# A change to a kernel

A Trainium2 kernel in raw Bass. Each change is traced through the code before it is run; then its result is given, and at the end why.

## The inputs

From the reference program:

~~~python
kernel_name = 'mk_metaformer_d2_conv_nhwc768_r4_f30307'
~~~

The reference program's inputs, by name, type and shape:

~~~text
x: float32 [4, 32, 32, 192]
L0_conv_qkv_w: float32 [576, 192]
L0_conv_qkv_b: float32 [576]
L0_conv_proj_w: float32 [192, 192]
L0_conv_proj_b: float32 [192]
L0_conv_rel_pos_h: float32 [63, 16]
L0_conv_rel_pos_w: float32 [63, 16]
L0_ffn_gate_w: float32 [8, 192]
L0_ffn_gate_bank: float32 [8, 192, 384]
L0_ffn_up_bank: float32 [8, 192, 384]
L0_ffn_down_bank: float32 [8, 384, 192]
L1_conv_qkv_w: float32 [576, 192]
L1_conv_qkv_b: float32 [576]
L1_conv_proj_w: float32 [192, 192]
L1_conv_proj_b: float32 [192]
L1_conv_rel_pos_h: float32 [63, 16]
L1_conv_rel_pos_w: float32 [63, 16]
L1_ffn_ln1_g: float32 [192]
L1_ffn_ln1_b: float32 [192]
L1_ffn_in_w: float32 [576, 192]
L1_ffn_in_b: float32 [576]
L1_ffn_out_w: float32 [192, 192]
L1_ffn_out_b: float32 [192]
L1_ffn_mlp_w1: float32 [192, 768]
L1_ffn_mlp_b1: float32 [768]
L1_ffn_mlp_w2: float32 [768, 192]
L1_ffn_mlp_b2: float32 [192]
L1_ffn_ln2_g: float32 [192]
L1_ffn_ln2_b: float32 [192]
L1_ffn_gate_w: float32 [4, 192]
L1_ffn_gate_b: float32 [4]
L1_ffn_exp_w1: float32 [4, 192, 768]
L1_ffn_exp_b1: float32 [4, 768]
L1_ffn_exp_w2: float32 [4, 768, 192]
L1_ffn_exp_b2: float32 [4, 192]
~~~

## The kernel

This version passes the check below. Parts that the changes do not touch are left out, as marked.

~~~python
from contextlib import ExitStack
import numpy as np
import concourse.bass as bass
from concourse import mybir
F32 = mybir.dt.float32
F16 = mybir.dt.float16
U32 = mybir.dt.uint32
ALU = mybir.AluOpType
ACT = mybir.ActivationFunctionType
AX = mybir.AxisListType
B, SIDE, C, NH, HD = 4, 32, 192, 12, 16
L = SIDE * SIDE
T = B * L
P = 128
TILES = T // P
CHUNK = 512
C0, C1 = P, C - P
# ... lines 18 to 30 left out
R_END = R_LOW + HD
QUARTERS = 4
def ts(i, n):
    return bass.ts(i, n)
class Pool:
    def __init__(self, nc, name):
        self.nc, self.name, self.stack, self.sems = nc, name, ExitStack(), []
    def __enter__(self):
        return self
    def __exit__(self, *what):
        if what[0] is None:
            nc, sems = self.nc, self.sems
            with nc.Block() as block:
                @block.sync
                def _(sp):
                    for s in sems:
                        sp.sem_clear(s)
        self.stack.close()
    def sb(self, name, width, dt=F32, parts=P):
        return self.stack.enter_context(self.nc.sbuf_tensor(f"{self.name}_{name}", [parts, width], dt))
    def ps(self, name, width=CHUNK):
        return self.stack.enter_context(self.nc.psum_tensor(f"{self.name}_{name}", [P, width], F32))
    def sem(self, name):
        s = self.stack.enter_context(self.nc.semaphore(f"{self.name}_{name}"))
        self.sems.append(s)
        return s
def linker(engine, sem):
    count = [0]
    def link(ins):
        count[0] += 1
        ins.then_inc(sem, 1)
        engine.wait_ge(sem, count[0])
    return link
def layer_norm(nc, name, src, eps, stats, turned_to, ident, gain=None, shift=None, parts=None, inner=None, direct=False):
    with Pool(nc, name) as m:
        mean, mdiff, vsum, var, std, rstd = (m.sb(n, TILES) for n in ("mean", "mdiff", "vsum", "var", "std", "rstd"))
        s_stats, s_chain, s_std = m.sem("stats"), m.sem("chain"), m.sem("std")
        s_norm, s_turned, s_evac = m.sem("norm"), m.sem("turned"), m.sem("evac")
        s_stored = m.sem("stored")
        s_hi, s_lo, s_f32 = m.sem("hi"), m.sem("lo"), m.sem("f32")
        nrm = [m.sb(f"nrm{u}", 4 * C) for u in range(2)]
        t0 = [m.ps(f"t0{u}") for u in range(2)]
        t1 = [m.ps(f"t1{u}") for u in range(2)]
# ... lines 74 to 201 left out
def qkv(nc, name, parts, vt, w, scratch, spare=None):
    rel = "rel_h" in w
    xa_hi, xa_lo, xb = parts
    W = 3 * C
# ... lines 206 to 208 left out
        raw_a, raw_b = m.sb("rawa", W), m.sb("rawb", W)
        ah, al = m.sb("ah", W, F16), m.sb("al", W, F16)
        bh, bl = m.sb("bh", W, F16), m.sb("bl", W, F16)
        bqk, bias, bv = m.sb("bqk", GROUPS), m.sb("bias", GROUPS), m.sb("bv", C)
        scale, gain = m.sb("scale", 1), m.sb("gain", 1)
        qt = [m.sb(f"qt{u}", CHUNK) for u in range(3)]
        high, low = m.sb("high", GROUPS * T, F16), m.sb("low", GROUPS * T, F16)
# ... lines 216 to 220 left out
        s_wh, s_wl, s_bias = m.sem("wh"), m.sem("wl"), m.sem("bias")
        s_qk, s_qt, s_hi, s_lo, s_st = m.sem("qk"), m.sem("qt"), m.sem("hi"), m.sem("lo"), m.sem("st")
# ... lines 223 to 279 left out
            def _(pool):
                pool.memset(bl[C1:P, :], 0.0).then_inc(s_zero, 1)
                pool.wait_ge(s_zero, 1)
                pool.memset(scale[0:GW, :], float(HD) ** -0.5).then_inc(s_init, 1)
                pool.memset(scale[GW:P, :], 1.0).then_inc(s_init, 1)
                pool.wait_ge(s_init, 2)
                for i, t in enumerate(th + tl if rel else ()):
                    pool.memset(t[GW:P, :], 0.0).then_inc(s_zero, 1)
                    pool.wait_ge(s_zero, i + 2)
# ... lines 289 to 432 left out
    half, first = qq // 4, qq % 4 * 4
    if k == 0:
        src = bank[:, :].rearrange("p (b s m) -> p b s m", b=B, s=2)
# ... lines 436 to 438 left out
        src = bank[:, :].rearrange("p (j n y) -> p n y j", j=4, y=QSIDE)
# ... lines 440 to 442 left out
def attention(nc, name, vt, rel, scratch, hot, ident16, by_pool, res, wo, bo, stats=None, room=None, spots=None, spare=None,
              ctx=None):
    with Pool(nc, name) as m:
# ... lines 446 to 449 left out
        RANK = 64 if rel else HD
# ... lines 451 to 467 left out
        past = by_pool["past"]
# ... lines 469 to 472 left out
        s_y, s_add, s_bn = m.sem("y"), m.sem("add"), m.sem("bn")
# ... lines 474 to 478 left out
        s_ones = m.sem("ones")
# ... lines 480 to 482 left out
        s_chain = m.sem("chain")
        s_m16, s_row, s_qm = m.sem("m16"), m.sem("maxrow"), m.sem("qamax")
        s_s, s_e, s_pv = m.sem("scores"), m.sem("exp"), m.sem("pv")
# ... lines 486 to 588 left out
        def score(pe, pair, u, h, kt, first=False):
# ... lines 590 to 612 left out
        def pe_pair(pe, turn, pair, u, skip=()):
# ... lines 614 to 890 left out
    def __init__(self, m, xt, w, experts, iota, bias=None, b2=None):
        self.xt, self.w, self.experts, self.bias, self.b2 = xt, w, experts, bias, b2
        self.iota = iota.unsqueeze(1).broadcast_to([P, 4, E8])
        self.gw = [m.sb("gw0", 32), m.sb("gw1", 32, parts=C1)]
        self.gb = m.sb("gb", experts) if bias is not None else None
        self.b2s = m.sb("b2", experts * C) if b2 is not None else None
        self.logits, self.value, self.comb, self.scaled = (
            m.sb(n, TILES * E8) for n in ("logits", "value", "comb", "scaled"))
        self.one = m.sb("one", TILES)
        self.few = m.sb("few", 4)
        self.key, self.val, self.top, self.picked, self.eq = (
            m.sb(n, 4 * E8) for n in ("key", "val", "top", "picked", "eq"))
        self.idx = m.sb("idx", 4 * E8, U32)
        self.s_gw, self.s_pad, self.s_begin = m.sem("gw"), m.sem("gwpad"), m.sem("begin")
        self.s_l, self.s_copy, self.s_turned = m.sem("logit"), m.sem("lcopy"), m.sem("lturned")
        self.s_read, self.s_exp, self.s_chain = m.sem("gread"), m.sem("gexp"), m.sem("gchain")
# ... lines 907 to 910 left out
    def cube(t):
        return t.rearrange("p (t e) -> p t e", e=E8)
# ... lines 913 to 917 left out
        for t, src in zip(self.gw, (self.w[0:C0, :], self.w[C0:C, :])):
# ... lines 919 to 943 left out
        link = linker(dve, self.s_begin)
        logits, value = self.cube(self.logits[:, :]), self.cube(self.value[:, :])
# ... lines 946 to 968 left out
        done = [0]
# ... lines 970 to 972 left out
        def link(ins):
            inc(ins)
            dve.wait_ge(self.s_chain, chunk * self.count + done[0])
        comb = self.cube(self.comb[:, ts(chunk, 4 * E8)])
        one = self.few[:, :]
        wide = one.unsqueeze(2).broadcast_to([P, 4, E8])
        top, picked, eq, idx, value = (self.cube(t[:, :]) for t in (
            self.top, self.picked, self.eq, self.idx, self.val))
        key = value if self.bias is None else self.cube(self.key[:, :])
# ... lines 982 to 991 left out
        def best():
            hold()
            for t in range(4):
                inc(dve.max(out=top[:, t, :], in_=key[:, t, :]))
            dve.wait_ge(self.s_chain, chunk * self.count + done[0])
# ... lines 997 to 1025 left out
W_SCALE = 64.0
def feed_forward(nc, name, parts, room, res, blocks, mt, w_up, w_down, ident, gate_bank=None, b_up=None, gate=None,
# ... lines 1028 to 1032 left out
    mats = (gate_bank, w_up) if gated else (w_up,)
    nm = len(mats)
    bw = mt * P
    hid = blocks * bw
    xa_hi, xa_lo, xb = parts
    assert per_turn * blocks * mt % ring == 0
    with Pool(nc, name) as m:
        ah = [m.sb(f"ah{i}", hid, F16) for i in range(nm)]
        al = [m.sb(f"al{i}", hid, F16) for i in range(nm)]
        bh = [m.sb(f"bh{i}", hid, F16) for i in range(nm)]
        bl = [m.sb(f"bl{i}", hid, F16) for i in range(nm)]
        raw_a = [[m.sb(f"ra{i}{r}", bw) for i in range(nm)] for r in range(2)]
        raw_b = [[m.sb(f"rb{i}{r}", bw) for i in range(nm)] for r in range(2)]
        dh, dl = (m.sb(n, blocks * mt * C, F16) for n in ("dh", "dl"))
        raw_d = [m.sb(f"rd{r}", mt * C) for r in range(2)]
        bu = m.sb("bu", blocks * mt) if b_up is not None else None
        bd = m.sb("bd", C) if b_down is not None else None
        hh, hl = ([t[:, u * mt * CHUNK:(u + 1) * mt * CHUNK] for u in range(2)] for t in room)
        h32 = m.sb("h32", 2 * CHUNK)
        s_buf = [m.sb(f"s{u}", CHUNK) for u in range(2)] if gated else None
        ups = [[m.ps(f"u{i}{k}") for i in range(nm)] for k in range(ring)]
        yps = [[m.ps(f"y{u}{k}") for k in range(2)] for u in range(2)]
        s_raw = [m.sem(f"raw{r}") for r in range(2)]
        s_wh, s_wl, s_b, s_zero = m.sem("wh"), m.sem("wl"), m.sem("b"), m.sem("zero")
        s_up, s_s, s_h32, s_hh, s_hl = (m.sem(n) for n in ("up", "s", "h32", "hh", "hl"))
        s_down, s_y, s_bias = m.sem("down"), m.sem("y"), m.sem("bias")
# ... lines 1059 to 1067 left out
        SPLITS = 2 * nm + 1
        def cut(blk):
            return slice(blk * bw, (blk + 1) * bw)
        with nc.Block() as block:
# ... lines 1072 to 1100 left out
            def _(pool):
                if gates:
                    gates.clear(pool)
                    pool.wait_ge(gates.s_pad, 2)
                for i, t in enumerate(bl):
                    pool.memset(t[C1:P, :], 0.0).then_inc(s_zero, 1)
                    pool.wait_ge(s_zero, i + 1)
# ... lines 1108 to 1156 left out
                def split_high(blk):
                    act.wait_ge(s_raw[blk % 2], 16 * (3 * nm + 1) * (blk // 2 + 1))
                    for i in range(nm):
                        for raw, high in ((raw_a, ah), (raw_b, bh)):
                            act.activation(high[i][:, cut(blk)], raw[blk % 2][i][:, :], ACT.Identity,
                                           scale=W_SCALE).then_inc(s_wh, 1)
                    act.activation(dh[:, blk * mt * C:(blk + 1) * mt * C], raw_d[blk % 2][:, :], ACT.Identity,
                                   scale=W_SCALE).then_inc(s_wh, 1)
                def high_part(it, c, blk, k):
                    n = unit(it, c, blk, k)
                    q = c * blocks + blk
                    if k == 0:
                        act.wait_ge(s_down, block_no(it, c, blk) + 1)
                    act.wait_ge(s_h32, n + (1 + ring))
                    i = (q * mt + k) % 2
                    act.activation(hh[q % 2][:, k * CHUNK:(k + 1) * CHUNK], h32[:, i * CHUNK:(i + 1) * CHUNK],
                                   ACT.Identity).then_inc(s_hh, 1)
# ... lines 1174 to 1213 left out
            def _(dve):
# ... lines 1215 to 1224 left out
                def low_part(it, c, blk, k):
                    n = unit(it, c, blk, k)
                    q = c * blocks + blk
                    i = (q * mt + k) % 2
                    dve.wait_ge(s_hh, n + (1 if gated else 1 + ring))
                    cols = slice(k * CHUNK, (k + 1) * CHUNK)
                    dve.tensor_tensor(hl[q % 2][:, cols], h32[:, i * CHUNK:(i + 1) * CHUNK], hh[q % 2][:, cols],
                                      ALU.subtract).then_inc(s_hl, 1)
# ... lines 1233 to 1288 left out
                if gates:
                    gates.begin(dve, yps[0], s_y)
                    dve.wait_ge(gates.s_exp, 1)
                if bd is not None:
                    dve.wait_ge(s_b, n_b * 16)
                    dve.tensor_tensor(res[:, :].rearrange("p (t f) -> p t f", t=TILES),
                                      res[:, :].rearrange("p (t f) -> p t f", t=TILES),
                                      bd[:, :].unsqueeze(1).broadcast_to([P, TILES, C]), ALU.add).then_inc(s_bias, 1)
                    dve.wait_ge(s_bias, 1)
                dve.sem_inc(s_hl, 2)
                run(dve, one_turn)
                if gated:
                    low_part(turns, *LAST_UNIT)
# ... lines 1302 to 1307 stand in the diff
        t0 = [m.ps(f"t0{u}") for u in range(2)]
        t1 = [m.ps(f"t1{u}") for u in range(2)]
        s_t, s_hi, s_lo = m.sem("turned"), m.sem("hi"), m.sem("lo")
        with nc.Block() as block:
            @block.tensor
            def _(pe):
                for n in range(TILES // 4):
                    if n >= 2:
                        pe.wait_ge(s_lo, 2 * n - 2)
                    for j in range(4):
                        t = 4 * n + j
                        pe.transpose(t0[n % 2][:, j * P:(j + 1) * P], src[:, t * C:t * C + C0], ident)
                        ins = pe.transpose(t1[n % 2][0:C1, j * P:(j + 1) * P], src[:, t * C + C0:(t + 1) * C], ident)
                    ins.then_inc(s_t, 1)
            @block.scalar
            def _(act):
                for n in range(TILES // 4):
                    act.wait_ge(s_t, n + 1)
                    cols = slice(n * CHUNK, (n + 1) * CHUNK)
                    act.activation(xa_hi[:, cols], t0[n % 2][:, :], ACT.Identity).then_inc(s_hi, 1)
                    act.activation(xb[0:C1, cols], t1[n % 2][0:C1, :], ACT.Identity).then_inc(s_hi, 1)
            @block.vector
            def _(dve):
                for n in range(TILES // 4):
                    cols = slice(n * CHUNK, (n + 1) * CHUNK)
                    dve.wait_ge(s_hi, 2 * n + 2)
                    dve.tensor_tensor(xa_lo[:, cols], t0[n % 2][:, :], xa_hi[:, cols], ALU.subtract).then_inc(s_lo, 1)
                    dve.tensor_tensor(xb[C1:P, cols], t1[n % 2][0:C1, :], xb[0:C1, cols],
                                      ALU.subtract).then_inc(s_lo, 1)
def build(nc, a, out, stop=99):
    with ExitStack() as ctx:
        def sb(name, width, dt=F32, parts=P):
            return ctx.enter_context(nc.sbuf_tensor(name, [parts, width], dt))
        x = sb("x", TILES * C)
        y = sb("y", TILES * C)
        vt = sb("vt", TILES * C)
        xt = [sb("xt0", T), sb("xt1", T)]
        ident, ident16 = sb("ident", P), sb("ident16", P, F16)
        iota, cols = sb("iota", 8), sb("cols", 8)
        stats = sb("stats", TILES * 6)
        scratch = {
# ... lines 1349 to 1357 stand in the diff
            with nc.Block() as block:
                @block.vector
                def _(dve):
                    for n in range(4):
                        dve.wait_ge(s_x[n], 16)
                        for t in range(8 * n, 8 * n + 8):
                            dve.bn_stats(stats[:, ts(t, 6)], x[:, ts(t, C)]).then_inc(s_bn, 1)
                @block.sync
                def _(sp):
# ... lines 1367 to 1370 left out
                    sp.dma_start(ident[:, :], a["ident"]).then_inc(s_in, 16)
                    sp.dma_start(ident16[:, :], a["ident16"]).then_inc(s_in, 16)
                    sp.dma_start(iota[:, :], a["iota"].broadcast_to([P, 8])).then_inc(s_in, 16)
                    for k, key in enumerate(("ln1_g", "ln1_b", "ln2_g", "ln2_b")):
                        sp.dma_start(cols[:, 2 * k:2 * k + 1], a[key][0:C0, :]).then_inc(s_in, 16)
                        sp.dma_start(cols[0:C1, 2 * k + 1:2 * k + 2], a[key][C0:C, :]).then_inc(s_in, 16)
                    sp.wait_ge(s_in, 11 * 16)
        idn = ident[:, :]
        def thirds(tile):
            wide = tile[:, :].bitcast(F16)
            return [wide[:, T * k:T * (k + 1)] for k in range(3)]
        parts = thirds(vt)
        hidden = [t[:, :].bitcast(F16) for t in xt]
        room = [t[:, 0:T].bitcast(F16) for t in (xt[0], xt[1], y)]
        stages = []
        def conv(l):
            w = {k: a[f"{l}_{k}"] for k in ("wqk", "bqk", "wv", "bv", "rel_h", "rel_w")}
            w["own"] = a["own"]
            stages.append(lambda: layer_norm(nc, l + "ln", x, 1e-6, stats, xt, idn, parts=thirds(y), direct=True))
            stages.append(lambda: qkv(nc, l + "qkv", thirds(y), vt, w, scratch, hidden))
# ... lines 1391 to 1400 stand in the diff
            with nc.sbuf_tensor("f1_parts", [P, TILES * C], F32) as wide:
                layer_norm(nc, "h", y, 1e-5, stats, xt, idn, gain=cols[:, 0:2], shift=cols[:, 2:4],
                           parts=thirds(wide), inner=x)
                qkv(nc, "f1qkv", thirds(wide), vt, w1, scratch)
        stages.append(hidden_qkv)
        stages.append(lambda: attention(nc, "f1att", vt, False, scratch, None, ident16[:, :], by_pool, y, a["f1_wo"], a["f1_bo"],
                                        ctx=[t[0:HALF, :] for t in hidden]))
        stages.append(lambda: turn(nc, "f1turn", y, parts, idn))
        stages.append(lambda: feed_forward(nc, "mlp", parts, hidden, y, 1, 6, a["mlp_w1"], a["mlp_w2"], idn, b_up=a["mlp_b1"], b_down=a["mlp_b2"], stats=stats))
        stages.append(lambda: layer_norm(nc, "xm", y, 1e-5, stats, xt, idn, gain=cols[:, 4:6], shift=cols[:, 6:8],
                                         parts=parts))
# ... lines 1412 to 1429 left out
def host_arrays(inputs):
# ... lines 1431 to 1437 left out
    wide = lambda w: w.transpose(1, 0, 2).reshape(C, -1)
# ... lines 1439 to 1443 left out
    a["mlp_w1"], a["mlp_w2"] = i["L1_ffn_mlp_w1"], i["L1_ffn_mlp_w2"]
    a["mlp_b1"] = i["L1_ffn_mlp_b1"].reshape(-1, P).T
    a["mlp_b2"] = i["L1_ffn_mlp_b2"][None]
    a["f1_gate"] = i["L1_ffn_gate_w"].T
    a["f1_gate_b"] = i["L1_ffn_gate_b"][None]
    a["exp_w1"] = wide(i["L1_ffn_exp_w1"])
    a["exp_b1"] = i["L1_ffn_exp_b1"].reshape(-1, P).T
    a["exp_w2"] = i["L1_ffn_exp_w2"].reshape(-1, C)
# ... lines 1452 to 1457 stand in the diff
    row, column = (np.equal.outer(np.arange(QSIDE), t) for t in (token % Q // QSIDE, token % QSIDE))
    a["hot"] = np.concatenate([row, row, column, column]).astype(np.float16)
    wide = np.equal.outer(np.arange(SIDE), token % Q % QSIDE + token // Q % 2 * QSIDE)
    a["spots"] = np.concatenate([row, wide]).astype(np.float16)
    return {k: np.ascontiguousarray(v) for k, v in a.items()}
def kernel(**inputs):
    import concourse.bacc as bacc
    from concourse.bass_utils import run_bass_kernel_spmd
# ... lines 1466 to 1474 left out
~~~

## The check

Each version is built for the chip and then run in the instruction-level simulator with its race detector on. The run must end, and the outputs must be finite and agree with the reference within bounds. A version can fail by a data race, a semaphore race, a deadlock, NaN or inf, wrong values, a read of memory that it has not written, or a refusal by the build. The simulator fills memory that was never written with NaN and refuses most reads of bytes that still belong to an earlier tile.

## Change 1, to the kernel above

~~~diff
--- before.py
+++ after.py
@@ -1302,6 +1302,458 @@
                 collect(turns, *LAST_BLOCK)
                 dve.wait_ge(s_y, T // CHUNK * blocks + 2)
                 finish(T // CHUNK - 1)
+SPAN = 256
+I32 = mybir.dt.int32
+def routed_experts(nc, name, res, rows, room, wide, stats, eps, ident, a, scratch, sent, experts, mt, w_gate, gate_bank,
+                   w_up, w_down):
+    bw, hid = mt * P, experts * mt * P
+    BLOCKS = 2 * T // SPAN + experts - 1
+    SLOTS = BLOCKS * SPAN // P
+    PAIR = 2 * TILES
+    AHEAD = 3
+    mats = (gate_bank, w_up)
+    SPLITS = 2 * len(mats) + 1
+    RAWS = 4
+    RAW = 4 * bw + mt * C
+    UNITS = 4
+    xn, yd = scratch["xn"], scratch["yd"]
+    with Pool(nc, name) as m:
+        ah, al, bh, bl = ([m.sb(f"{n}{i}", hid, F16) for i in range(2)] for n in ("ah", "al", "bh", "bl"))
+        dh, dl = (m.sb(n, experts * mt * C, F16) for n in ("dh", "dl"))
+        spare = [wide[:, r * RAW:(r + 1) * RAW] for r in range(2)] + [m.sb(f"raw{r}", RAW)[:, :] for r in range(2)]
+        raw_a = [[t[:, i * bw:(i + 1) * bw] for i in range(2)] for t in spare]
+        raw_b = [[t[:, (2 + i) * bw:(3 + i) * bw] for i in range(2)] for t in spare]
+        raw_d = [t[:, 4 * bw:RAW] for t in spare]
+        gw = [m.sb("gw0", experts), m.sb("gw1", experts, parts=C1)]
+        upper, ones = m.sb("upper", P, F16), m.sb("ones", P, F16)
+        place = m.sb("place", 1)
+        COUNT, LIMIT, TRI = 0, P, P + 16
+        table = m.sb("table", TRI + 2 * experts * experts)
+        mean, mdiff, vsum, var, std, rstd = (m.sb(n, TILES) for n in ("mean", "mdiff", "vsum", "var", "std", "rstd"))
+        key, cand, first, second, slots = (m.sb(n, TILES * experts) for n in ("key", "cand", "first", "second", "slots"))
+        chosen = m.sb("chosen", TILES * experts, F16)
+        top = m.sb("top", 2 * TILES)
+        one, low_one = m.sb("one", TILES), m.sb("lowone", TILES)
+        slot, slot_hi, slot_lo = (m.sb(n, PAIR) for n in ("slot", "slothi", "slotlo"))
+        full, ends, tri = m.sb("full", experts * 16), m.sb("ends", 2 * experts), m.sb("tri", 2 * experts * experts)
+        owner, owner_i = m.sb("owner", BLOCKS), m.sb("owneri", BLOCKS, I32)
+        past = m.sb("past", BLOCKS * experts)
+        ids, empty, token = m.sb("ids", SLOTS), m.sb("empty", SLOTS), m.sb("token", SLOTS)
+        take, give = m.sb("take", SLOTS, U32), m.sb("give", SLOTS, U32)
+        half = [t[:, :].bitcast(F16) for t in room]
+        lo_hot = wide[:, :].bitcast(F16)[:, 0:PAIR * P]
+        hi_hot = half[0][:, 0:PAIR * SLOTS]
+        by_place = half[1][:, 0:PAIR * SLOTS]
+        by_pick = rows[:, :].bitcast(F16)[:, 0:PAIR * SLOTS]
+        at = PAIR * SLOTS
+        hh = [half[0][:, at + u * mt * SPAN:at + (u + 1) * mt * SPAN] for u in range(2)]
+        hl = [half[0][:, at + (2 + u) * mt * SPAN:at + (3 + u) * mt * SPAN] for u in range(2)]
+        at = (PAIR * SLOTS + 1) // 2
+        fetched = [room[1][:, at + u * 2 * C:at + (u + 1) * 2 * C] for u in range(AHEAD)]
+        done = [rows[:, at + u * 2 * C:at + (u + 1) * 2 * C] for u in range(AHEAD)]
+        at = PAIR * P
+        rest = wide[:, :].bitcast(F16)
+        xhi, xlo, xb = ([rest[:, at + (2 * k + u) * SPAN:at + (2 * k + u + 1) * SPAN] for u in range(2)] for k in range(3))
+        at = (at + 6 * SPAN) // 2
+        s_buf = [wide[:, at + u * SPAN:at + (u + 1) * SPAN] for u in range(2)]
+        h32 = [wide[:, at + (2 + u) * SPAN:at + (3 + u) * SPAN] for u in range(2)]
+        banks = [m.ps(f"bank{k}") for k in range(8)]
+        t0, t1 = banks[0:2], banks[2:4]
+        logits, ranks, counts, lists = banks[4:8]
+        turned, units, sums = banks[0:2], banks[2:6], banks[6:8]
+        s_const, s_gw, s_pad = m.sem("const"), m.sem("gw"), m.sem("pad")
+        s_raw = [m.sem(f"raw{r}") for r in range(RAWS)]
+        s_wh, s_wl = m.sem("wh"), m.sem("wl")
+        s_chain, s_std, s_norm, s_xn = m.sem("chain"), m.sem("std"), m.sem("norm"), m.sem("xn")
+        s_turn, s_f32, s_lg = m.sem("turn"), m.sem("f32"), m.sem("logits")
+        s_exp, s_route, s_chosen, s_rank = m.sem("exp"), m.sem("route"), m.sem("chosen"), m.sem("rank")
+        s_hot, s_picks, s_list, s_idx, s_owner = m.sem("hot"), m.sem("picks"), m.sem("list"), m.sem("idx"), m.sem("owner")
+        s_hi, s_lo, s_tr = m.sem("xhi"), m.sem("xlo"), m.sem("trans")
+        s_up, s_s, s_h32, s_hh, s_hl, s_down, s_y = (m.sem(n) for n in ("up", "s", "h32", "hh", "hl", "down", "y"))
+        s_back = [m.sem(f"back{n}") for n in range(T // CHUNK)]
+        s_add, s_bn = m.sem("add"), m.sem("bn")
+        s_fetch, s_sent = sent["fetch"], sent["sent"]
+        def cube(t):
+            return t.rearrange("p (t e) -> p t e", e=experts)
+        def cut(blk):
+            return slice(blk * bw, (blk + 1) * bw)
+        def per_token(t):
+            return t.unsqueeze(2).broadcast_to([P, TILES, experts])
+        with nc.Block() as block:
+            @block.sync
+            def _(sp):
+                def load_weights(blk):
+                    r = blk % RAWS
+                    if blk >= RAWS:
+                        sp.wait_ge(s_wl, SPLITS * (blk - RAWS + 1))
+                    for i, src in enumerate(mats):
+                        sp.dma_start(raw_a[r][i], src[0:C0, cut(blk)]).then_inc(s_raw[r], 16)
+                        for k in range(2):
+                            sp.dma_start(raw_b[r][i][C1 * k:C1 * (k + 1), :], src[C0:C, cut(blk)]).then_inc(s_raw[r], 16)
+                    sp.dma_start(raw_d[r].rearrange("p (k n) -> p k n", n=C),
+                                 w_down[cut(blk), :].rearrange("(k p) n -> p k n", p=P)).then_inc(s_raw[r], 16)
+                for t, src in zip(gw, (w_gate[0:C0, :], w_gate[C0:C, :])):
+                    sp.dma_start(t[:, :], src).then_inc(s_gw, 16)
+                for blk in range(RAWS - 1):
+                    load_weights(blk)
+                sp.dma_start(upper[:, :], a["upper"]).then_inc(s_const, 16)
+                sp.dma_start(place[:, :], a["place"]).then_inc(s_const, 16)
+                sp.dma_start(table[:, :], a["table"].broadcast_to([P, TRI + 2 * experts * experts])).then_inc(s_const, 16)
+                for n in range(T // CHUNK):
+                    sp.wait_ge(s_norm, 4 * n + 4)
+                    sp.dma_start(xn[n * CHUNK:(n + 1) * CHUNK, :].rearrange("(t p) f -> p t f", p=P),
+                                 rows[:, n * 4 * C:(n + 1) * 4 * C].rearrange("p (t f) -> p t f", t=4)).then_inc(s_xn, 16)
+                for blk in range(RAWS - 1, experts):
+                    load_weights(blk)
+                sp.wait_ge(s_xn, 16 * (T // CHUNK))
+                for r in range(AHEAD):
+                    sp.wait_ge(s_sent[r], 32 * len(range(r, BLOCKS, AHEAD)))
+                for n in range(T // CHUNK):
+                    for k, tile in enumerate((rows, wide)):
+                        src = yd[k * T + n * CHUNK:k * T + (n + 1) * CHUNK, :]
+                        sp.dma_start(tile[:, n * 4 * C:(n + 1) * 4 * C].rearrange("p (t f) -> p t f", t=4),
+                                     src.rearrange("(t p) f -> p t f", p=P)).then_inc(s_back[n], 16)
+            @block.gpsimd
+            def _(pool):
+                for i, t in enumerate(bl):
+                    pool.memset(t[C1:P, :], 0.0).then_inc(s_pad, 1)
+                    pool.wait_ge(s_pad, i + 1)
+                pool.memset(ones[:, :], 1.0).then_inc(s_pad, 1)
+                pool.wait_ge(s_const, 48)
+                pool.wait_ge(s_xn, 16 * (T // CHUNK))
+                pool.wait_ge(s_hot, 2)
+                pool.tensor_tensor(by_pick.rearrange("p (k s) -> p k s", s=SLOTS),
+                                   hi_hot.rearrange("p (k s) -> p k s", s=SLOTS),
+                                   table[:, COUNT:COUNT + PAIR].unsqueeze(2).broadcast_to([P, PAIR, SLOTS]),
+                                   ALU.mult).then_inc(s_picks, 1)
+                def fetch(b):
+                    u = b % AHEAD
+                    if b >= AHEAD:
+                        pool.wait_ge(s_tr, b - AHEAD + 1)
+                    for j in range(2):
+                        pool.indirect_dma_start(
+                            fetched[u][:, j * C:(j + 1) * C], None, xn[:, :],
+                            bass.IndirectOffsetOnAxis(take[:, 2 * b + j:2 * b + j + 1], 0)).then_inc(s_fetch[u], 16)
+                def send(b):
+                    u = b % AHEAD
+                    pool.wait_ge(s_y, b + 1)
+                    for j in range(2):
+                        pool.indirect_dma_start(
+                            yd[:, :], bass.IndirectOffsetOnAxis(give[:, 2 * b + j:2 * b + j + 1], 0),
+                            done[u][:, j * C:(j + 1) * C], None,
+                            bounds_check=2 * T - 1, oob_is_err=False).then_inc(s_sent[u], 16)
+                pool.wait_ge(s_idx, 2)
+                for b in range(AHEAD):
+                    fetch(b)
+                for b in range(BLOCKS):
+                    if b + AHEAD < BLOCKS:
+                        fetch(b + AHEAD)
+                    send(b)
+            @block.tensor
+            def _(pe):
+                def logit(n):
+                    pe.wait_ge(s_f32, 2 * n + 2)
+                    for j in range(4):
+                        t = 4 * n + j
+                        for k, c in enumerate((C0, C1)):
+                            ins = pe.matmul(logits[:, t * experts:(t + 1) * experts], room[k][0:c, t * P:(t + 1) * P],
+                                            gw[k][0:c, :], start=k == 0, stop=k == 1)
+                    ins.then_inc(s_lg, 1)
+                pe.wait_ge(s_gw, 32)
+                for n in range(T // CHUNK):
+                    pe.wait_ge(s_norm, 4 * n + 4)
+                    if n >= 2:
+                        pe.wait_ge(s_f32, 2 * n - 2)
+                    for j in range(4):
+                        t = 4 * n + j
+                        pe.transpose(t0[n % 2][:, j * P:(j + 1) * P], rows[:, t * C:t * C + C0], ident)
+                        ins = pe.transpose(t1[n % 2][0:C1, j * P:(j + 1) * P], rows[:, t * C + C0:(t + 1) * C], ident)
+                    ins.then_inc(s_turn, 1)
+                    if n:
+                        logit(n - 1)
+                logit(T // CHUNK - 1)
+                pe.wait_ge(s_chosen, 1)
+                pe.wait_ge(s_const, 48)
+                pe.wait_ge(s_pad, 3)
+                for t in range(TILES):
+                    pe.matmul(counts[:, 0:experts], ones[:, :], chosen[:, t * experts:(t + 1) * experts],
+                              start=t == 0, stop=t == TILES - 1)
+                pe.matmul(ranks[:, 0:TILES * experts], upper[:, :], chosen[:, :], start=True, stop=False)
+                for t in range(TILES - 1):
+                    later = TILES - 1 - t
+                    ins = pe.matmul(ranks[:, (t + 1) * experts:TILES * experts].rearrange("p (t e) -> p t e", e=experts),
+                                    ones[:, :],
+                                    chosen[:, t * experts:(t + 1) * experts].unsqueeze(1).broadcast_to([P, later, experts]),
+                                    start=False, stop=t == TILES - 2)
+                ins.then_inc(s_rank, 1)
+                pe.wait_ge(s_hot, 3)
+                for k in range(PAIR):
+                    one_lo, cols = lo_hot[:, k * P:(k + 1) * P], slice(k * SLOTS, (k + 1) * SLOTS)
+                    pe.matmul(lists[:, 0:SLOTS], one_lo, by_place[:, cols], start=k == 0, stop=k == PAIR - 1)
+                pe.wait_ge(s_picks, 1)
+                for k in range(PAIR):
+                    one_lo, cols = lo_hot[:, k * P:(k + 1) * P], slice(k * SLOTS, (k + 1) * SLOTS)
+                    ins = pe.matmul(lists[:, P:P + SLOTS], one_lo, by_pick[:, cols], start=k == 0, stop=k == PAIR - 1)
+                ins.then_inc(s_list, 1)
+                def transposes(b):
+                    u = b % 2
+                    pe.wait_ge(s_fetch[b % AHEAD], 32 * (b // AHEAD + 1))
+                    if b >= 2:
+                        pe.wait_ge(s_lo, 2 * (b - 1))
+                    for j in range(2):
+                        src, cols = fetched[b % AHEAD][:, j * C:(j + 1) * C], slice(j * P, (j + 1) * P)
+                        pe.transpose(turned[u][:, cols], src[:, 0:C0], ident)
+                        ins = pe.transpose(turned[u][0:C1, SPAN + j * P:SPAN + (j + 1) * P], src[:, C0:C], ident)
+                    ins.then_inc(s_tr, 1)
+                def rise(b, e):
+                    u = b % 2
+                    pe.wait_ge(s_lo, 2 * b + 2)
+                    for k in range(mt):
+                        n = b * mt + k
+                        if n >= UNITS:
+                            pe.wait_ge(s_h32, n - UNITS + 1)
+                        for i in range(2):
+                            ha, la, hb, lb = (t[i][:, bass.ds(e * bw, bw)][:, k * P:(k + 1) * P] for t in (ah, al, bh, bl))
+                            bank = units[n % UNITS][:, i * SPAN:(i + 1) * SPAN]
+                            pe.matmul(bank, ha, xhi[u], start=True, stop=False)
+                            pe.matmul(bank, la, xhi[u], start=False, stop=False)
+                            pe.matmul(bank, ha, xlo[u], start=False, stop=False)
+                            pe.matmul(bank, hb, xb[u], start=False, stop=False)
+                            ins = pe.matmul(bank, lb, xb[u], start=False, stop=True)
+                        ins.then_inc(s_up, 1)
+                def fall(b, e):
+                    u = b % 2
+                    pe.wait_ge(s_hl, mt * (b + 1))
+                    if b >= 2:
+                        pe.wait_ge(s_y, b - 1)
+                    for j in range(2):
+                        for k in range(mt):
+                            x = slice(k * SPAN + j * P, k * SPAN + (j + 1) * P)
+                            down_h, down_l = (t[:, bass.ds(e * (mt * C), mt * C)][:, k * C:(k + 1) * C] for t in (dh, dl))
+                            for i, (h, d) in enumerate(((hh, down_h), (hh, down_l), (hl, down_h))):
+                                ins = pe.matmul(sums[u][:, j * C:(j + 1) * C], h[u][:, x], d,
+                                                start=k == 0 and i == 0, stop=k == mt - 1 and i == 2)
+                    ins.then_inc(s_down, 1)
+                pe.wait_ge(s_owner, 1)
+                pe.wait_ge(s_wl, SPLITS * experts)
+                transposes(0)
+                before = None
+                for b in range(BLOCKS):
+                    e = pe.value_load(owner_i[0:1, b:b + 1], min_val=0, max_val=experts - 1)
+                    if b + 1 < BLOCKS:
+                        transposes(b + 1)
+                    rise(b, e)
+                    if b:
+                        fall(b - 1, before)
+                    before = e
+                fall(BLOCKS - 1, before)
+            @block.scalar
+            def _(act):
+                def split_high(blk):
+                    r = blk % RAWS
+                    act.wait_ge(s_raw[r], 16 * (3 * len(mats) + 1) * (blk // RAWS + 1))
+                    for i in range(2):
+                        for raw, high in ((raw_a, ah), (raw_b, bh)):
+                            act.activation(high[i][:, cut(blk)], raw[r][i], ACT.Identity, scale=W_SCALE).then_inc(s_wh, 1)
+                    act.activation(dh[:, blk * mt * C:(blk + 1) * mt * C], raw_d[r], ACT.Identity,
+                                   scale=W_SCALE).then_inc(s_wh, 1)
+                act.wait_ge(s_chain, 6)
+                act.activation(std[:, :], var[:, :], ACT.Sqrt).then_inc(s_std, 1)
+                for n in range(T // CHUNK):
+                    act.wait_ge(s_turn, n + 1)
+                    cols = slice(n * CHUNK, (n + 1) * CHUNK)
+                    for k, (tile, c) in enumerate(((t0[n % 2], C0), (t1[n % 2], C1))):
+                        act.activation(room[k][0:c, cols], tile[0:c, :], ACT.Identity).then_inc(s_f32, 1)
+                    if n % 2:
+                        split_high(n // 2)
+                for blk in range(T // CHUNK // 2, experts - 2):
+                    split_high(blk)
+                act.wait_ge(s_route, 1)
+                act.activation(key[:, :], cand[:, :], ACT.Exp).then_inc(s_exp, 1)
+                for blk in range(experts - 2, experts):
+                    split_high(blk)
+                def x_high(b):
+                    u = b % 2
+                    act.wait_ge(s_tr, b + 1)
+                    act.activation(xhi[u], turned[u][:, 0:SPAN], ACT.Identity).then_inc(s_hi, 1)
+                    act.activation(xb[u][0:C1, :], turned[u][0:C1, SPAN:2 * SPAN], ACT.Identity).then_inc(s_hi, 1)
+                def high_part(n):
+                    b, k = n // mt, n % mt
+                    if k == 0 and b >= 2:
+                        act.wait_ge(s_down, b - 1)
+                    act.wait_ge(s_h32, n + 1)
+                    act.activation(hh[b % 2][:, k * SPAN:(k + 1) * SPAN], h32[n % 2], ACT.Identity).then_inc(s_hh, 1)
+                def result(b):
+                    u = b % AHEAD
+                    act.wait_ge(s_down, b + 1)
+                    if b >= AHEAD:
+                        act.wait_ge(s_sent[u], 32 * (b // AHEAD))
+                    act.activation(done[u], sums[b % 2][:, 0:2 * C], ACT.Identity, scale=1.0 / W_SCALE).then_inc(s_y, 1)
+                x_high(0)
+                for b in range(BLOCKS):
+                    for k in range(mt):
+                        n = b * mt + k
+                        act.wait_ge(s_up, n + 1)
+                        if n >= 2:
+                            act.wait_ge(s_h32, n - 1)
+                        act.activation(s_buf[n % 2], units[n % UNITS][:, 0:SPAN], ACT.Silu,
+                                       scale=1.0 / W_SCALE).then_inc(s_s, 1)
+                        if n:
+                            high_part(n - 1)
+                        if k == 0 and b + 1 < BLOCKS:
+                            x_high(b + 1)
+                        if k == 1 and b >= 2:
+                            result(b - 2)
+                high_part(BLOCKS * mt - 1)
+                for b in range(BLOCKS - 2, BLOCKS):
+                    result(b)
+            @block.vector
+            def _(dve):
+                link = linker(dve, s_chain)
+                half_of = stats[:, :].rearrange("p (t s) -> p s t", s=6)
+                link(dve.tensor_tensor(mean[:, :], half_of[:, 1, :], half_of[:, 4, :], ALU.add))
+                link(dve.tensor_tensor(mdiff[:, :], half_of[:, 1, :], half_of[:, 4, :], ALU.subtract))
+                link(dve.tensor_tensor(vsum[:, :], half_of[:, 2, :], half_of[:, 5, :], ALU.add))
+                link(dve.tensor_tensor(mdiff[:, :], mdiff[:, :], mdiff[:, :], ALU.mult))
+                link(dve.tensor_scalar(vsum[:, :], vsum[:, :], 1.0 / C, eps, ALU.mult, ALU.add))
+                link(dve.scalar_tensor_tensor(out=var[:, :], in0=mdiff[:, :], scalar=0.25, in1=vsum[:, :],
+                                              op0=ALU.mult, op1=ALU.add))
+                link(dve.tensor_scalar(mean[:, :], mean[:, :], 0.5, None, ALU.mult))
+                dve.wait_ge(s_std, 1)
+                link(dve.reciprocal(rstd[:, :], std[:, :]))
+                link(dve.tensor_tensor(std[:, :], rstd[:, :], rstd[:, :], ALU.mult))
+                link(dve.tensor_tensor(std[:, :], std[:, :], var[:, :], ALU.mult))
+                link(dve.tensor_scalar(std[:, :], std[:, :], -0.5, 1.5, ALU.mult, ALU.add))
+                link(dve.tensor_tensor(rstd[:, :], rstd[:, :], std[:, :], ALU.mult))
+                for t in range(TILES):
+                    dve.tensor_scalar(rows[:, t * C:(t + 1) * C], res[:, t * C:(t + 1) * C], mean[:, t:t + 1],
+                                      rstd[:, t:t + 1], ALU.subtract, ALU.mult).then_inc(s_norm, 1)
+                def split_low(blk):
+                    r = blk % RAWS
+                    dve.wait_ge(s_wh, SPLITS * (blk + 1))
+                    for i in range(2):
+                        for raw, high, low, n in ((raw_a, ah, al, P), (raw_b, bh, bl, C1)):
+                            dve.scalar_tensor_tensor(out=low[i][0:n, cut(blk)], in0=raw[r][i][0:n, :], scalar=W_SCALE,
+                                                     in1=high[i][0:n, cut(blk)], op0=ALU.mult,
+                                                     op1=ALU.subtract).then_inc(s_wl, 1)
+                    cols = slice(blk * mt * C, (blk + 1) * mt * C)
+                    dve.scalar_tensor_tensor(out=dl[:, cols], in0=raw_d[r], scalar=W_SCALE, in1=dh[:, cols],
+                                             op0=ALU.mult, op1=ALU.subtract).then_inc(s_wl, 1)
+                for blk in range(experts - 2):
+                    split_low(blk)
+                lg = cube(logits[:, 0:TILES * experts])
+                key3, cand3, first3, second3, slots3 = (cube(t[:, :]) for t in (key, cand, first, second, slots))
+                experts_row = table[:, COUNT:COUNT + experts].unsqueeze(1).broadcast_to([P, TILES, experts])
+                dve.wait_ge(s_const, 48)
+                dve.wait_ge(s_lg, T // CHUNK)
+                link(dve.tensor_reduce(one[:, :], lg, AX.X, ALU.max))
+                dve.tensor_tensor(cand3, lg, per_token(one[:, :]), ALU.subtract).then_inc(s_route, 1)
+                dve.wait_ge(s_exp, 1)
+                link(dve.tensor_reduce(one[:, :], key3, AX.X, ALU.add))
+                link(dve.reciprocal(one[:, :], one[:, :]))
+                link(dve.tensor_tensor(key3, key3, per_token(one[:, :]), ALU.mult))
+                def best(k, hot):
+                    link(dve.tensor_reduce(top[:, k * TILES:(k + 1) * TILES], key3, AX.X, ALU.max))
+                    link(dve.tensor_tensor(cand3, key3, per_token(top[:, k * TILES:(k + 1) * TILES]), ALU.is_equal))
+                    link(dve.scalar_tensor_tensor(out=cand[:, :].rearrange("p (t e) -> p t e", e=experts), in0=cand3,
+                                                  scalar=-float(experts), in1=experts_row, op0=ALU.mult, op1=ALU.add))
+                    link(dve.tensor_reduce(low_one[:, :], cand3, AX.X, ALU.min))
+                    link(dve.tensor_tensor(hot, cand3, per_token(low_one[:, :]), ALU.is_equal))
+                best(0, first3)
+                link(dve.scalar_tensor_tensor(out=key3, in0=first3, scalar=-4.0, in1=key3, op0=ALU.mult, op1=ALU.add))
+                best(1, second3)
+                dve.tensor_tensor(chosen[:, :], first[:, :], second[:, :], ALU.add).then_inc(s_chosen, 1)
+                link(dve.tensor_tensor(one[:, :], top[:, 0:TILES], top[:, TILES:PAIR], ALU.add))
+                link(dve.tensor_scalar(one[:, :], one[:, :], 1e-8, None, ALU.add))
+                link(dve.reciprocal(one[:, :], one[:, :]))
+                link(dve.tensor_tensor(top[:, :].rearrange("p (k t) -> p k t", k=2),
+                                       top[:, :].rearrange("p (k t) -> p k t", k=2),
+                                       one[:, :].unsqueeze(1).broadcast_to([P, 2, TILES]), ALU.mult))
+                dve.wait_ge(s_rank, 1)
+                link(dve.tensor_tensor(full[:, :].rearrange("p (e j) -> p e j", j=16),
+                                       counts[:, 0:experts].unsqueeze(2).broadcast_to([P, experts, 16]),
+                                       table[:, LIMIT:LIMIT + 16].unsqueeze(1).broadcast_to([P, experts, 16]), ALU.is_gt))
+                link(dve.tensor_reduce(low_one[:, 0:experts], full[:, :].rearrange("p (e j) -> p e j", j=16), AX.X, ALU.add))
+                link(dve.tensor_tensor(tri[:, :].rearrange("p (k e) -> p k e", e=experts),
+                                       table[:, TRI:TRI + 2 * experts * experts].rearrange("p (k e) -> p k e", e=experts),
+                                       low_one[:, 0:experts].unsqueeze(1).broadcast_to([P, 2 * experts, experts]), ALU.mult))
+                link(dve.tensor_reduce(ends[:, :], tri[:, :].rearrange("p (k e) -> p k e", e=experts), AX.X, ALU.add))
+                link(dve.scalar_tensor_tensor(out=slots3, in0=ends[:, 0:experts].unsqueeze(1).broadcast_to([P, TILES, experts]),
+                                              scalar=float(SPAN), in1=cube(ranks[:, 0:TILES * experts]),
+                                              op0=ALU.mult, op1=ALU.add))
+                for k, hot in enumerate((first3, second3)):
+                    link(dve.tensor_tensor(cand3, slots3, hot, ALU.mult))
+                    link(dve.tensor_reduce(slot[:, k * TILES:(k + 1) * TILES], cand3, AX.X, ALU.add))
+                link(dve.tensor_scalar(slot_hi[:, :], slot[:, :], 1.0 / P, -0.49609375, ALU.mult, ALU.add))
+                link(dve.tensor_scalar(slot_hi[:, :], slot_hi[:, :], 12582912.0, -12582912.0, ALU.add, ALU.add))
+                link(dve.scalar_tensor_tensor(out=slot_lo[:, :], in0=slot_hi[:, :], scalar=-float(P), in1=slot[:, :],
+                                              op0=ALU.mult, op1=ALU.add))
+                dve.wait_ge(s_wl, SPLITS * (experts - 2))
+                dve.tensor_tensor(hi_hot.rearrange("p (k s) -> p k s", s=SLOTS),
+                                  table[:, COUNT:COUNT + SLOTS].unsqueeze(1).broadcast_to([P, PAIR, SLOTS]),
+                                  slot_hi[:, :].unsqueeze(2).broadcast_to([P, PAIR, SLOTS]), ALU.is_equal).then_inc(s_hot, 1)
+                dve.wait_ge(s_hot, 1)
+                dve.tensor_scalar(by_place, hi_hot, place[:, :], None, ALU.mult).then_inc(s_hot, 1)
+                dve.tensor_tensor(lo_hot.rearrange("p (k s) -> p k s", s=P),
+                                  table[:, COUNT:COUNT + P].unsqueeze(1).broadcast_to([P, PAIR, P]),
+                                  slot_lo[:, :].unsqueeze(2).broadcast_to([P, PAIR, P]), ALU.is_equal).then_inc(s_hot, 1)
+                link(dve.tensor_tensor(past[:, :].rearrange("p (b e) -> p b e", e=experts),
+                                       table[:, COUNT:COUNT + BLOCKS].unsqueeze(2).broadcast_to([P, BLOCKS, experts]),
+                                       ends[:, experts:2 * experts].unsqueeze(1).broadcast_to([P, BLOCKS, experts]),
+                                       ALU.is_ge))
+                link(dve.tensor_reduce(owner[:, :], past[:, :].rearrange("p (b e) -> p b e", e=experts), AX.X, ALU.add))
+                dve.tensor_scalar(owner_i[:, :], owner[:, :], float(experts - 1), None, ALU.min).then_inc(s_owner, 1)
+                for blk in range(experts - 2, experts):
+                    split_low(blk)
+                dve.wait_ge(s_list, 1)
+                link(dve.tensor_scalar(ids[:, :], lists[:, P:P + SLOTS], float(P), -1.0, ALU.mult, ALU.add))
+                link(dve.tensor_tensor(ids[:, :], ids[:, :], lists[:, 0:SLOTS], ALU.add))
+                link(dve.tensor_scalar(token[:, :], ids[:, :], 0.0, None, ALU.max))
+                link(dve.tensor_scalar(empty[:, :], token[:, :], float(T), -float(T), ALU.is_ge, ALU.mult))
+                dve.tensor_tensor(take[:, :], token[:, :], empty[:, :], ALU.add).then_inc(s_idx, 1)
+                dve.wait_ge(s_idx, 1)
+                link(dve.tensor_scalar(empty[:, :], ids[:, :], 0.0, 1.0e5, ALU.is_lt, ALU.mult))
+                dve.tensor_tensor(give[:, :], ids[:, :], empty[:, :], ALU.add).then_inc(s_idx, 1)
+                def x_low(b):
+                    u = b % 2
+                    dve.wait_ge(s_hi, 2 * b + 2)
+                    dve.tensor_tensor(xlo[u], turned[u][:, 0:SPAN], xhi[u], ALU.subtract).then_inc(s_lo, 1)
+                    dve.tensor_tensor(xb[u][C1:P, :], turned[u][0:C1, SPAN:2 * SPAN], xb[u][0:C1, :],
+                                      ALU.subtract).then_inc(s_lo, 1)
+                def low_part(n):
+                    b, k = n // mt, n % mt
+                    dve.wait_ge(s_hh, n + 1)
+                    cols = slice(k * SPAN, (k + 1) * SPAN)
+                    dve.tensor_tensor(hl[b % 2][:, cols], h32[n % 2], hh[b % 2][:, cols], ALU.subtract).then_inc(s_hl, 1)
+                x_low(0)
+                for b in range(BLOCKS):
+                    for k in range(mt):
+                        n = b * mt + k
+                        dve.wait_ge(s_s, n + 1)
+                        if n >= 2:
+                            dve.wait_ge(s_hl, n - 1)
+                        dve.scalar_tensor_tensor(out=h32[n % 2], in0=units[n % UNITS][:, SPAN:2 * SPAN],
+                                                 scalar=1.0 / W_SCALE, in1=s_buf[n % 2], op0=ALU.mult,
+                                                 op1=ALU.mult).then_inc(s_h32, 1)
+                        if n:
+                            low_part(n - 1)
+                        if k == 0 and b + 1 < BLOCKS:
+                            x_low(b + 1)
+                low_part(BLOCKS * mt - 1)
+                for n in range(T // CHUNK):
+                    dve.wait_ge(s_back[n], 32)
+                    for k, tile in enumerate((rows, wide)):
+                        if k:
+                            dve.wait_ge(s_add, 8 * n + 4)
+                        for t in range(4 * n, 4 * n + 4):
+                            cols = slice(t * C, (t + 1) * C)
+                            dve.scalar_tensor_tensor(out=res[:, cols], in0=tile[:, cols],
+                                                     scalar=top[:, k * TILES + t:k * TILES + t + 1], in1=res[:, cols],
+                                                     op0=ALU.mult, op1=ALU.add).then_inc(s_add, 1)
+                    dve.wait_ge(s_add, 8 * n + 8)
+                    for t in range(4 * n, 4 * n + 4):
+                        dve.bn_stats(stats[:, ts(t, 6)], res[:, t * C:(t + 1) * C]).then_inc(s_bn, 1)
+                dve.wait_ge(s_bn, TILES)
 def turn(nc, name, src, parts, ident):
     xa_hi, xa_lo, xb = parts
     with Pool(nc, name) as m:
@@ -1349,9 +1801,12 @@
             "qk": nc.dram_tensor("qk_parts", [2, B * NH, 2, HD, L], F16, kind="Internal").ap(),
             "rel": nc.dram_tensor("rel_parts", [2, B * NH, 2, 2, QSIDE, L], F16, kind="Internal").ap(),
             "o": nc.dram_tensor("o_sums", [B * NH // 2, P, CHUNK], F32, kind="Internal").ap(),
+            "xn": nc.dram_tensor("normed_rows", [T, C], F32, kind="Internal").ap(),
+            "yd": nc.dram_tensor("expert_rows", [2 * T, C], F32, kind="Internal").ap(),
             "rz": nc.dram_tensor("rz_rows", [2 * B * NH, CHUNK], F32, kind="Internal").ap(),
         }
         by_pool = {"past": 0} | {k: ctx.enter_context(nc.semaphore(f"{k}_by_pool")) for k in ("z", "rzst", "numinv")}
+        sent = {k: [ctx.enter_context(nc.semaphore(f"{k}{r}_by_pool")) for r in range(3)] for k in ("fetch", "sent")}
         with Pool(nc, "start") as m:
             s_in, s_bn = m.sem("in"), m.sem("bn")
             s_x = [m.sem(f"x{n}") for n in range(4)]
@@ -1391,10 +1846,8 @@
             stages.append(lambda: attention(nc, l + "att", vt, True, scratch, a["hot"], ident16[:, :], by_pool, x, a[f"{l}_wo"],
                                             a[f"{l}_bo"], stats, room, a["spots"], spare=y[:, T:T + 2 * L]))
         conv("c0")
-        stages.append(lambda: layer_norm(nc, "f0ln", x, 1e-5, stats, xt, idn, parts=parts))
-        stages.append(lambda: feed_forward(nc, "f0", parts, hidden, x, 8, 3, a["f0_up"], a["f0_down"], idn, gate_bank=a["f0_bank"],
-                                           gate=dict(xt=xt, w=a["f0_gate"], experts=8, iota=iota[:, :]),
-                                           stats=stats))
+        stages.append(lambda: routed_experts(nc, "f0", x, y, xt, vt, stats, 1e-5, idn, a, scratch, sent, 8, 3,
+                                             a["f0_gate"], a["f0_bank"], a["f0_up"], a["f0_down"]))
         conv("c1")
         w1 = {k: a[f"f1_{k}"] for k in ("wqk", "bqk", "wv", "bv")}
         def hidden_qkv():
@@ -1452,6 +1905,11 @@
     a["exp_b2"] = i["L1_ffn_exp_b2"].reshape(1, -1)
     a["ident"] = np.eye(P, dtype=np.float32)
     a["ident16"] = np.eye(P, dtype=np.float16)
+    a["upper"] = np.triu(np.ones((P, P), dtype=np.float16), 1)
+    a["place"] = np.arange(1, P + 1, dtype=np.float32)[:, None]
+    e = np.arange(8)
+    a["table"] = np.concatenate([np.arange(P), 256 * np.arange(16), (e[None] < e[:, None]).ravel(),
+                                 (e[None] <= e[:, None]).ravel()]).astype(np.float32)[None]
     a["iota"] = np.arange(8, dtype=np.float32)[None]
     a["own"] = (np.arange(GW)[:, None] // HD == np.arange(GH)[None]).astype(np.float32) * np.float32(HD ** 0.5)
     token = np.arange(L)
~~~

### Trace

1. Hunks in order.
 - Hunk 1 adds `routed_experts`: eight PSUM banks, about 45 pool semaphores, tiles in a `Pool`, overlays on `rows` (y), `room` (xt) and `wide` (vt), and five engine programs.
 - Hunk 2 adds DRAM tensors `xn` [4096,192] and `yd` [8192,192], plus six persistent semaphores in `sent`.
 - Hunk 3 replaces the `f0ln` and `f0` stages with one call: 8 experts, mt 3.
 - Hunk 4 adds host arrays `upper`, `place`, `table`.

2. Constants. bw 384, hid 3072, BLOCKS 32+7 = 39, SLOTS 78, PAIR 64, RAW 1536+576 = 2112, TRI 144. The table needs 144+128 = 272 values; the host gives 128+16+64+64 = 272. The declaration of new inputs is left out.

3. Does SBUF hold it? Printed persistent tiles: x, y, vt 73,728; xt 32,768; the small ones about 1,600; together about 108,096 bytes. New pool: 49,152 (ah..bl) + 18,432 (dh, dl) + 16,896 (raw) + about 13,556 (the rest) = 98,036. The sum 206,132 is under the about 208 KiB that the Trainium skill's SBUF page leaves. The margin is about 6,700 bytes, and rounding some fifty small tiles costs less.

4. Do the overlays stay in bounds? vt: `lo_hot` ends at f32 column 4096, `xhi/xlo/xb` at 4864, `s_buf` and `h32` at 5888 of 6144. xt0: `hi_hot` 4992 f16, hh/hl to 8064 of 8192. xt1: `by_place`, then `fetched` from f32 2496 to 3648 of 4096. y: `done` to 3648 of 6144. No overlay overlaps a live sibling; raw slots 0 and 1 (to 4224) do overlap `lo_hot` and `xhi[0]`.

5. Is that raw overlap ordered? Slots 0 and 1 serve experts 0, 1, 4, 5. `lo_hot` follows `dve.wait_ge(s_wl, SPLITS * (experts - 2))`, 30 splits, so 0 to 5 are finished, and each low split waited for its ACT split. Experts 6 and 7 use slots 2 and 3. Closed.

6. Weight loading. Seven DMAs give 112, equal to `16 * (3 * len(mats) + 1)`. Load 4 waits s_wl 5, load 7 waits 20. ACT splits 0..3 in the transpose loop; split 3 needs load 3, which SP issues after s_norm 32, and DVE produces all norms before any split. Splits 4 and 5 need low splits 0 and 1. Splits 6 and 7 come after `s_route`, which needs only low splits to 5. No cycle.

7. Normalising and gating. ACT takes `var` at s_chain 6, the sixth link. The last PE transposes into t0/t1 wait s_f32 12 for n = 7, so ACT has emptied the bank. `logit(7)` waits 16. DVE reads `logits` at s_lg 8. Each ACT/DVE exchange through `cand` and `key` has s_route and s_exp. A tie resolves to the lowest index by `cand = hit * -8 + e`; `first` then takes 4 off the chosen probability, at most 1, so it cannot win again.

8. Ranks. `upper` is one for k < m, so the matmul counts earlier tokens in the tile. The loop adds tile t's totals to all later tiles. The first matmul covers all 256 columns with start, so the later ones accumulate on set bits, and nothing else uses that bank meanwhile. `counts` has a bank of its own. `s_pad` 3 is two `bl` clears plus `ones`.

9. Places. `full` counts ceil(count/256), at most 16 for 4096 tokens. The first half of `tri` is exclusive, the second inclusive. Blocks total at most 39. For slot 128q+r, the offset -0.49609375 leaves q-0.496 to q+0.496, which the 12582912 rounding takes to q. `owner` counts passed ends and is capped at 7, so idle blocks use expert 7.

10. Lists. `by_place` carries p+1 and `by_pick` carries k, both exact in F16. ids = 128k + p, or -1 when empty. `take` is ids modulo 4096, or 0. `give` is ids or 99999, above `bounds_check=2 * T - 1`, so dropped. Two groups share `lists`; the first stops before the second starts, and start clears bits, not data. `by_pick` is written on Pool from SBUF only, after s_hot 2 and all `xn` stores, and PE waits s_picks.

11. Question: do banks change roles safely? `turned` reuses t0: PE saw s_f32 16. Units use banks 2 to 5; DVE's last reads there (logits, ranks) precede s_hot 3. Sums use 6 and 7; DVE reads `lists` before s_idx, which leads through Pool's fetch to s_fetch and PE. Closed.

12. First trips of the main loop. PE: `transposes(0)`, then b = 0: load e, `transposes(1)`, `rise(0)` at s_lo 2. ACT runs `x_high(0)`, DVE `x_low(0)`, both after s_tr 1. Units 0 to 2 need no s_h32; unit 4 needs 1. ACT Silu, DVE h32, ACT hh, DVE hl follow unit by unit.

13. Middle trip, b = 10. `transposes(11)` waits s_lo 20, blocks 0..9, freeing turned[1]. Its s_tr 12 also certifies `rise(9)` earlier on PE, so `x_high(11)` may rewrite xhi[1]; the PSUM page of the Trainium skill has PE matmuls complete in program order. Unit 30 waits s_h32 27, its bank's unit 26. ACT and DVE read one unit bank in turn, through s_s. `fall(9)` waits s_hl 30 and s_y 8. s_y 8 is result(7), issued at ACT block 9, k = 1, which needs units already raised, `fall(7)`, and earlier transposes and sends. No cycle.

14. hh reuse: the first unit of block 10 waits s_down 9, that is `fall(8)`, which PE issues in trip 9. hl is behind s_hh. h32 reuse waits s_hl n-1; s_buf reuse waits s_h32 n-1. All counts match.

15. Fetch and send. `fetch(b)` waits s_tr b-2, the old occupant's transposes. Each slot adds 32 per use, and the next use starts only after PE passed the wait, so partial counts do not mix. result(b) waits s_sent 32*(b//3), all earlier sends from that slot. Last trip: 13 uses per slot, 416, which SP waits for on all three. The DMA page warns that DMAs are unordered without completion waits; every reuse has one.

16. Does anything race in `yd`? Up to three blocks, two scatters each, may be in flight onto `yd[:, :]`. Every assignment has a unique slot, so target rows are distinct and all 8192 get written. A detector that counts a scatter as touching the whole tensor could object; the Trainium skill does not say how it is judged. By actual rows there is no overlap.

17. Return. `rows` and `wide` are overwritten after all s_sent; the last send follows s_down 39, hence all s_hl, PE reads and ACT reads. s_back[n] reaches 32 from two loads, waited at the total. DVE adds k = 0, waits 8n+4, adds k = 1, waits 8n+8, then bn_stats. `top` holds normalised weights in [k, t] order.

18. PE operands use `bass.ds(e * bw, bw)` with e loaded from `owner_i` after s_owner; sizes stay inside 3072 and 4608, and all weights and `bl` pads are final by s_wl 40 and s_pad 3. `before` must survive one trip, which register allocation should carry. DVE instructions take at most one PSUM tensor each. y is free here: c1's layer norm rewrites it.

19. Forecast: no printed line breaks an order, a count or a range. The riskiest access is the dynamic scatter into `yd`, closed by unique slots and SP's wait of 416 per slot; what remains is how the detector models scatters and dynamic operands. A pass is expected.

Verdict before the run: it passes the check (chance of passing: 77 in 100).

### Result

The version passed the check. It also gave the right result on a Trainium2 chip.

## Why change 1 passed

A near version produced NaN or inf:

~~~text
NonfiniteError: expert_rows has 2496 nan elements, 2.5390625%
~~~

From that version to this one:

~~~diff
--- before.py
+++ after.py
@@ -1686,5 +1686,5 @@
                     link(dve.tensor_reduce(slot[:, k * TILES:(k + 1) * TILES], cand3, AX.X, ALU.add))
                 link(dve.tensor_scalar(slot_hi[:, :], slot[:, :], 1.0 / P, -0.49609375, ALU.mult, ALU.add))
-                link(dve.tensor_scalar(slot_hi[:, :], slot_hi[:, :], 8388608.0, -8388608.0, ALU.add, ALU.add))
+                link(dve.tensor_scalar(slot_hi[:, :], slot_hi[:, :], 12582912.0, -12582912.0, ALU.add, ALU.add))
                 link(dve.scalar_tensor_tensor(out=slot_lo[:, :], in0=slot_hi[:, :], scalar=-float(P), in1=slot[:, :],
                                               op0=ALU.mult, op1=ALU.add))
~~~

The line most easily broken is the rounding of `slot_hi`, `12582912.0, -12582912.0`. After the shift by -0.49609375, slots with quotient 0 can be negative. 12582912 is 1.5 times 2^23, so fp32 spacing is 1 on both sides, and every slot 128q+r rounds to q.

The near version uses 8388608, which is 2^23. Just below it the spacing is 0.5. For slots 0 to 31 the shifted value runs from -0.49609375 to -0.25390625, so the sum becomes 8388607.5 and `slot_hi` becomes -0.5; from slot 32 the value rounds to 0. No entry of `table` equals -0.5, so those picks set nothing in `hi_hot`, reach neither list and are never sent. Their rows of `yd` keep the simulator's NaN.

The message fits: 2496 elements are 13 rows of 192, and 2.5390625% of 512 rows is 13 rows, the size of one load back from `yd`. That the remaining missing rows lie in other loads is likely; the message does not show it. The deciding rule is fp32 spacing, with the constants from the code and the fp32 compute from the Trainium skill's VectorE page.

The trace in hindsight. The forecast was right. Step 9 decided it: it gave the range q-0.496 to q+0.496, which the recount confirms (r = 127 gives 0.49609375), and credited the 12582912 rounding, though it did not say that the constant must work for negative inputs at q = 0. Step 16's claim that all 8192 rows get written rests on it.

The SBUF sum of 206,132, the 45 pool semaphores and the 416 per slot recount correctly. Step 2 noted that the input declaration is left out. The pass settles for the checker step 16's doubt about scatters in flight onto `yd` and step 18's about the loaded expert index; the chip run returned the right result too.

To carry over. When a kernel rounds by adding and subtracting a large fp32 constant, test the smallest input after any offset: if it can be negative, 2^23 leaves half steps, while 1.5 times 2^23 rounds to whole numbers on both sides. Then check whether an index that matches no table entry leaves rows unwritten.
